# A change to a kernel

A Trainium2 kernel in raw Bass. Each change is traced through the code before it is run; then its result is given, and at the end why.

## The inputs

From the reference program:

~~~python
kernel_name = 'mk_flamingo_gated_d1_seqx_r4_e6f380'
~~~

The reference program's inputs, by name, type and shape:

~~~text
x: float32 [8, 512, 256]
ctx_1024: float32 [8, 512, 256]
g_xattn: float32 [1]
g_ffn: float32 [1]
L0_xattn_igate_w: float32 [8, 768]
L0_xattn_igate_b: float32 [8]
L0_xattn_fgate_w: float32 [8, 768]
L0_xattn_fgate_b: float32 [8]
L0_xattn_ln_scale: float32 [256]
L0_ffn_w1: float32 [8, 704, 256]
L0_ffn_w2: float32 [8, 256, 704]
L0_ffn_w3: float32 [8, 704, 256]
L0_ffn_new_w1: float32 [1, 704, 256]
L0_ffn_new_w2: float32 [1, 256, 704]
L0_ffn_new_w3: float32 [1, 704, 256]
L0_ffn_gate_weight: float32 [8, 256]
L0_ffn_new_gate_weight: float32 [1, 256]
L0_ffn_gate_bias: float32 [1]
~~~

## The kernel

This version passes the check below. Parts that the changes do not touch are left out, as marked.

~~~python
from collections import namedtuple
from contextlib import ExitStack
import concourse.bass as bass
from concourse import mybir
ALU = mybir.AluOpType
ACT = mybir.ActivationFunctionType
AX = mybir.AxisListType
F32 = mybir.dt.float32
BF16 = mybir.dt.bfloat16
I32 = mybir.dt.int32
U32 = mybir.dt.uint32
P = 128
NB, S, D, NH = 8, 512, 256, 8
DH = D // NH
DV = DH + 1
NC = S // P
NT = NB * NC
BH = NB * NH
TOK = NB * S
NE, HID, TOPK = 9, 704, 2
KD = D // P
HG = 4
NM = 6
HREM = HID - 5 * P
W13 = KD * 2 * HID
W2C = NM * D
WE = W13 + W2C
WALL = NE * WE
WCH = WALL // NT
SLOT = 256
SIZE = (512, 256, 128, 64)
CAP = (9, 9, 9, 10)
NL = len(SIZE)
BASE = tuple(sum(s * c for s, c in zip(SIZE[:l], CAP[:l])) for l in range(NL))
FIRST = tuple(sum(CAP[:l]) for l in range(NL))
CUTS = (-SIZE[0],) + SIZE[1:] + tuple(-s for s in SIZE[:-1])
NSET = sum(CAP)
# ... lines 38 to 44 stand in the diff
NEG = -1e30
def build(nc, x, kv, wgate, fib, lnrow, gsc, wroute, rbias, wts, out):
    with ExitStack() as ctx:
        def sb(name, shape, dt=F32):
            return ctx.enter_context(nc.sbuf_tensor(name, shape, dt))
        def sem(name):
            return ctx.enter_context(nc.semaphore(name))
# ... lines 52 to 56 left out
        y_d = dram("y_d", [TOK, YW], F32)
        bank = ctx.enter_context(nc.psum_tensor("bank", [P, 8, 512], F32))
# ... lines 59 to 62 left out
        identf = sb("identf", [P, P]); identb = sb("identb", [P, P], BF16)
# ... lines 64 to 70 left out
        wr = sb("wr", [P, KD, NE]); rb = sb("rb", [P, NE])
# ... lines 72 to 76 left out
        yT = [sb(f"yT{w}", [P, KD, P]) for w in range(2)]; lg = sb("lg", [P, NT, NE])
        attn_ctx = ExitStack()
        def attn(name, shape, dt=F32):
            return attn_ctx.enter_context(nc.sbuf_tensor(name, shape, dt))
# ... lines 81 to 89 left out
        def late(name, shape, dt=F32):
            return late_ctx.enter_context(nc.sbuf_tensor(name, shape, dt))
# ... lines 92 to 100 left out
        def early(name, shape, dt=F32):
            return early_ctx.enter_context(nc.sbuf_tensor(name, shape, dt))
# ... lines 103 to 112 left out
        s_iota = sem("s_iota"); s_const = sem("s_const"); s_small = sem("s_small"); s_tanh = sem("s_tanh")
        s_set = sem("s_set"); s_set1 = sem("s_set1"); s_wz = sem("s_wz"); s_mz = sem("s_mz"); s_sel = sem("s_sel"); s_wwin = sem("s_wwin"); s_lsg = sem("s_lsg")
        a_x = [sem(f"a_x{n}") for n in range(NB)]; a_k = [sem(f"a_k{n}") for n in range(NB)]
        a_st = sem("a_st"); a_mv = sem("a_mv"); a_lv = sem("a_lv"); a_rs = sem("a_rs"); a_q = sem("a_q")
        a_tr = sem("a_tr"); a_qt = sem("a_qt"); a_gp = sem("a_gp")
        g_act = sem("g_act"); g_pl = sem("g_pl"); g_dve = sem("g_dve"); g_am = sem("g_am"); g_col = sem("g_col")
        g_dec = sem("g_dec"); g_e = sem("g_e"); s_dec = sem("s_dec"); g_cols = sem("g_cols")
        b_kv = [sem(f"b_kv{w}") for w in range(2)]
        b_am = [sem(f"b_am{w}") for w in range(2)]; b_e = [sem(f"b_e{w}") for w in range(2)]; b_qe = sem("b_qe")
        b_dl = sem("b_dl"); b_s = sem("b_s"); b_D = sem("b_D"); b_C = sem("b_C")
        b_kw = sem("b_kw"); b_uz = sem("b_uz"); b_st = sem("b_st")
        b_h = sem("b_h"); b_n = sem("b_n"); b_ho = sem("b_ho")
        b_Ch = sem("b_Ch"); b_Cl = sem("b_Cl"); b_vh = sem("b_vh"); b_vl = sem("b_vl")
        w_in = [sem(f"w_in{w}") for w in range(2)]; w_hi = sem("w_hi"); w_lo = sem("w_lo")
        w_out = [sem(f"w_out{w}") for w in range(2)]
        c_x = [sem(f"c_x{w}") for w in range(2)]; c_st2 = sem("c_st2"); c_mv2 = sem("c_mv2"); c_st3 = sem("c_st3"); c_mv3 = sem("c_mv3")
        c_nb = sem("c_nb"); c_lv = sem("c_lv"); c_rs = sem("c_rs"); c_xa = sem("c_xa"); c_xn = sem("c_xn"); c_x2 = sem("c_x2"); c_y = sem("c_y"); c_yT = sem("c_yT"); c_yc = sem("c_yc")
        c_lp = sem("c_lp"); c_lg = sem("c_lg"); c_x2o = [sem(f"c_x2o{c}") for c in range(NC)]; c_yo = [sem(f"c_yo{c}") for c in range(NC)]
        s_pace = sem("s_pace")
        def fence(eng):
            eng.sem_inc(s_pace, 1)
        def ge(eng, sem, val):
            if isinstance(val, int):
                if val > 0:
                    eng.wait_ge(sem, val)
                return
            eng.wait_ge(sem, val)
            if eng.engine in (nc.sync.engine, nc.gpsimd.engine):
                fence(eng)
# ... lines 142 to 242 left out
        GATES = bank[:, 4, :]
# ... lines 244 to 246 left out
        def a_pe_gates(pe, p):
            pair = (ORDER[2 * p], ORDER[2 * p + 1])
            def tiles4(row, src, k, stop):
                for first, col0 in ((0, BH), (BH, 2 * BH)):
                    for n in pair:
                        o = col0 - n % 4 * NH
                        q = first + n // 4 * 32
                        mm = nc.tensor.matmul(GATES[q:q + 32, :], wwin[:, row, o:o + 32], src[:, n, :, k * P:(k + 1) * P],
# ... lines 255 to 261 left out
            for k in range(KD):
                mm = tiles4(k, qT, k, p == NB // 2 - 1 and k == KD - 1)
            mm.then_inc(a_gp, 1)
        def a_pe_turn(pe, i):
            for v in range(2):
                ge(pe, a_q, i * NC + (2 * v + 2))
                ge(pe, a_qt, i * 2 + (v - 3))
                for j in range(2):
                    for k in range(KD):
                        mm = nc.tensor.transpose(bank[:, 2 * (i % 2) + v, (2 * j + k) * P:(2 * j + k + 1) * P],
# ... lines 272 to 300 left out
        def g_pe_all(pe):
            pe.wait_ge(g_act, 7)
            for k, src in enumerate((gw, gn)):
                for c in range(NC):
                    mm = nc.tensor.transpose(bank[:, 2 + k, c * BH:(c + 1) * BH], src[:, c * P:(c + 1) * P],
# ... lines 306 to 368 left out
        UO = 2 * P
        LG0 = 2 * P
# ... lines 371 to 408 left out
        def w_pool(pool, n):
# ... lines 410 to 413 left out
            for i in range(3):
                cols = slice(i * third, (i + 1) * third)
                ins = nc.gpsimd.tensor_tensor(whl[w][:, 1, cols], wst[w][:, cols], whl[w][:, 0, cols], ALU.subtract)
            ins.then_inc(w_lo, 1)
        def b_s_pe(pe, t):
# ... lines 419 to 421 left out
            for g in range(2):
                for j in range(HG):
                    rows = slice(DH * j, DH * (j + 1))
                    mm = nc.tensor.matmul(bank[:, 4 + j, g * P:(g + 1) * P], kT[rows, b, c, g * P:(g + 1) * P],
                                          qT[rows, b, c, g * P:(g + 1) * P], start=True, stop=True)
            if t and c:
                u = t - 1
                ge(pe, b_kw, states(u) + 1)
                for g in range(2):
                    for j in range(HG):
                        hd = g * HG + j
                        mm = nc.tensor.matmul(bank[DH * j:DH * (j + 1), 4 + g, UO + DV * j:UO + DV * (j + 1)],
# ... lines 434 to 447 left out
        def b_pv_pe(pe, t):
# ... lines 449 to 458 left out
            for g in range(2):
# ... lines 460 to 467 left out
                for j in range(HG):
                    mm = nc.tensor.matmul(hp[:, g, j, :], Cl[k][:, j * P:(j + 1) * P], vp[t % 2][:, 0, g * HG + j, :],
# ... lines 470 to 490 left out
        def b_kw_pool(pool, t):
            b, c = t // NC, t % NC
            if c < NC - 1:
# ... lines 494 to 496 left out
                nc.gpsimd.tensor_tensor(kw[t % 2][:, :].rearrange("p (h e) -> p h e", e=DH), vk,
                                        col[:, t, 0:NH].unsqueeze(2).to_broadcast([P, NH, DH]), ALU.mult).then_inc(b_kw, 1)
        def b_qe_pool(pool, t):
            b, c = t // NC, t % NC
            if c:
                ge(pool, b_e[b % 2], 16 * HG * (b // 2 + 1))
                ge(pool, b_h, t - 1)
                nc.gpsimd.tensor_tensor(qE[t % 2][:, :].rearrange("p (g s) -> p g s", g=2),
                                        qT[:, b, c, :].rearrange("p (g s) -> p g s", g=2),
                                        EB[b % 2][:, :, c * P:(c + 1) * P], ALU.mult).then_inc(b_qe, 1)
        def b_c_dve(dve, t):
            for g in range(2):
# ... lines 509 to 513 left out
                nc.vector.scalar_tensor_tensor(by4(Cm[t % 2][g][:, :]), bank[:, 4:8, g * P:(g + 1) * P], SCALE,
                                               by4(Dm[t % 2][g][:, :]), ALU.mult, ALU.mult).then_inc(b_C, 1)
# ... lines 516 to 521 left out
        def b_st_dve(dve, t):
            V = nc.vector
            b, c = t // NC, t % NC
            if c < NC - 1:
# ... lines 526 to 528 left out
                if c == 0:
                    V.tensor_copy(St[0][:, :, :], ub).then_inc(b_st, 1)
                else:
                    if t == 1:
                        ge(dve, s_dec, 16 * HG)
                    for g in range(2):
                        ins = V.scalar_tensor_tensor(St[c % 2][:, g, :], St[1 - c % 2][:, g, :], dec[:, b, g, c:c + 1],
                                                     ub[:, g, :], ALU.mult, ALU.add)
                    ins.then_inc(b_st, 1)
        def b_h_dve(dve, t):
# ... lines 539 to 545 left out
            V.scalar_tensor_tensor(byg(n2[:, :]), x, N_EPS, byg(n1[:, :]), ALU.add, ALU.max).then_inc(b_n, 1)
            ge(dve, b_n, t * 3 + 2)
            V.reciprocal(n3[:, :], n2[:, :]).then_inc(b_n, 1)
            ge(dve, b_n, t * 3 + 3)
            ge(dve, c_xn, t - 3)
            V.tensor_tensor(h[:, c, :].rearrange("p (g h e) -> p g h e", g=2, e=DH), hp[:, :, :, 0:DH],
                            byg(n3[:, :]).unsqueeze(3).to_broadcast([P, 2, HG, DH]), ALU.mult).then_inc(b_ho, 1)
# ... lines 553 to 578 left out
        def c_nb_dve(dve, t):
# ... lines 580 to 586 left out
            nc.vector.scalar_tensor_tensor(nb[:, r, lo:hi], mv[:, r, lo:hi, 0], -1.0, rs[:, r, lo:hi], ALU.mult, ALU.mult).then_inc(c_nb, 1)
        def c_hn_act(act, t):
# ... lines 589 to 592 left out
            nc.scalar.activation(x2[:, c, :], h[:, c, :], ACT.Identity, bias=nb[:, c, 0:1], scale=rs[:, c, 0:1]).then_inc(c_xn, 1)
        def c_y_act(act, t):
# ... lines 595 to 599 left out
            nc.scalar.activation(y[:, c, :], x2[:, c, :], ACT.Identity, bias=nb[:, r, 1:2], scale=rs[:, r, 1:2]).then_inc(c_y, 1)
        def c_rs_act(act, t):
# ... lines 602 to 604 left out
            ge(act, c_mv3, t - 1)
            ge(act, c_xn, t - 3)
            ge(act, c_y, t - 5)
# ... lines 608 to 621 stand in the diff
            ge(pool, c_xn, t + 1)
            G.tensor_tensor(x2[:, c, :], x2[:, c, :], lsg[:, :], ALU.mult).then_inc(c_xa, 1)
            ge(pool, c_xa, t + 1)
            ge(pool, c_x[b % 2], 16 * (b // 2) + 16)
# ... lines 626 to 641 stand in the diff
            if 0 <= t < NT:
                b_pv_pe(pe, t)
            if 1 <= t + 2 < NT:
# ... lines 645 to 655 stand in the diff
                c_y_act(act, t - 3)
            if 1 <= t + 2 < NT:
# ... lines 658 to 664 stand in the diff
            if 0 <= t < NT + 2:
                c_rs_act(act, t)
            if t in PIECE:
# ... lines 668 to 674 left out
        def slot_dve(dve, t):
# ... lines 676 to 680 left out
                c_stx_dve(dve, t - 2)
            if 0 <= t + 1 < NT - 1:
# ... lines 683 to 688 stand in the diff
                b_cl_dve(dve, t + 2)
        def slot_pool(pool, t):
# ... lines 691 to 712 left out
            if 0 <= t - 4 < NT:
                c_y_store(sp, t - 4)
# ... lines 715 to 721 stand in the diff
        ends4 = sb("ends4", [P, NL, NE]); beg4 = sb("beg4", [P, NL, NE]); thr = sb("thr", [P, NL - 1, NE]); jmp = sb("jmp", [P, NL - 1, NE])
        off = sb("off", [P, NE]); setp = sb("setp", [P, 1]); held = sb("held", [P, NL, NE]); sid = sb("sid", [P, 1])
        sdg = sb("sdg", [P, NSET], BF16); past = sb("past", [P, NL - 1, NE, NT])
        pk = sb("pk", [P, 2, NE, NT]); pk1 = sb("pk1", [P, 2, NT]); pki = sb("pki", [P, 2, NT], I32)
        qki = sb("qki", [P, 2, NT], I32); qk = sb("qk", [P, 2, NT]); rk = sb("rk", [P, 2, NT])
        eoff = sb("eoff", [1, NSET], I32)
        rkb = sb("rkb", [P, 2, NT], BF16); qkb = sb("qkb", [P, 2, NT], BF16)
# ... lines 729 to 735 stand in the diff
        PARTS = ((0, NT - 8), (NT - 8, NT))
        NTOP = 13
        def r_score_dve(dve, i):
            V = nc.vector
            a, z = PARTS[i]
            dve.wait_ge(c_lg, z // NC)
            V.tensor_tensor(zr[:, a:z, :], lg[:, a:z, :], rb[:, :].unsqueeze(1).to_broadcast([P, z - a, NE]), ALU.add).then_inc(r_act, 1)
        def r_score_act(act, i):
# ... lines 744 to 773 stand in the diff
            def step(ins):
                n[0] += 1
# ... lines 776 to 793 stand in the diff
            step(V.tensor_tensor(Cx[:, :, :].rearrange("p e t -> p (e t)"), Ci[:, :, :].rearrange("p e t -> p (e t)"), totp,
                                 ALU.subtract))
            first = Cx[:, :, 0]
            V.scalar_tensor_tensor(nei[:, :], Ci[:, :, NT - 1], 63.0, first, ALU.add, ALU.subtract)
            step(V.tensor_tensor(pos[:, :, :].rearrange("p e t -> p (e t)"), bank[:, 0, 0:NE * NT],
                                 Cx[:, :, :].rearrange("p e t -> p (e t)"), ALU.add))
# ... lines 800 to 809 left out
            V.scalar_tensor_tensor(held[:, :, :], ends4[:, :, :], setp[:, 0:1], turn[:, :, :], ALU.is_le, ALU.mult)
            step(V.tensor_tensor(past[:, :, :, :], pos[:, :, :].unsqueeze(1).to_broadcast([P, NL - 1, NE, NT]),
                                 thr[:, :, :].unsqueeze(3).to_broadcast([P, NL - 1, NE, NT]), ALU.is_ge))
            V.tensor_tensor(jmp[:, :, :], beg4[:, 1:, :], ends4[:, 0:NL - 1, :], ALU.subtract)
            V.tensor_tensor(off[:, :], beg4[:, 0, :], first, ALU.subtract)
            step(V.tensor_reduce(sid[:, :], held[:, :, :].rearrange("p l e -> p (l e)"), AX.X, ALU.add))
# ... lines 816 to 826 stand in the diff
            step(V.tensor_copy(qkb[:, :, :], qki[:, :, :]))
            step(V.scalar_tensor_tensor(rkb[:, :, :], qk[:, :, :], -float(P), pk1[:, :, :], ALU.mult, ALU.add))
            for w in range(2):
# ... lines 830 to 838 stand in the diff
            V = nc.vector
            w, t0 = i % 2, i * NC
            ge(dve, r_qv, i - 1)
            V.tensor_tensor(Qe[w][:, :, :, :], rowjb[:, 0:NQ].unsqueeze(1).unsqueeze(1).to_broadcast([P, 2, NC, NQ]),
                            qkb[:, :, t0:t0 + NC].unsqueeze(3).to_broadcast([P, 2, NC, NQ]), ALU.is_equal).then_inc(r_Q, 1)
            ge(dve, r_mm, i - 1)
            V.tensor_tensor(R_[w][:, :, :, :], rowjb[:, :].unsqueeze(1).unsqueeze(1).to_broadcast([P, 2, NC, P]),
                            rkb[:, :, t0:t0 + NC].unsqueeze(3).to_broadcast([P, 2, NC, P]), ALU.is_equal).then_inc(r_R, 1)
        def r_onehot_act(act, i):
# ... lines 848 to 852 left out
            for t in range(NC):
                ins = nc.scalar.activation(Qv[w][:, :, t, 1, :], Qe[w][:, :, t, :], ACT.Copy, scale=float(t0 + t))
            ins.then_inc(r_qv, 1)
        def r_onehot_pe(pe, i):
# ... lines 857 to 859 left out
            for k in range(2):
                for t in range(NC):
                    mm = nc.tensor.matmul(bank[:, 2, 0:2 * NQ], R_[w][:, k, t, :], Qv[w][:, k, t, :, :].rearrange("p v q -> p (v q)"),
                                          start=(i == 0 and k == 0 and t == 0), stop=(i == NB - 1 and k == 1 and t == NC - 1))
            mm.then_inc(r_mm, 1)
        def r_tab_dve(dve):
            V = nc.vector
            dve.wait_ge(r_mm, NB)
            V.tensor_copy(tB[:, :], bank[:, 2, 0:NQ]).then_inc(r_tab, 1)
# ... lines 869 to 883 stand in the diff
                col = (BASE[l] + SIZE[l] * i) // P
                least = l == NL - 1
                for half in range(max(SIZE[l] // SLOT, 1)):
                    pn = min(SIZE[l], P)
                    tiles = [(NQ + i // 2 if least and i % 2 else col + 2 * half + j, 0, pn) for j in range(max(min(SIZE[l], SLOT) // P, 1))]
# ... lines 889 to 892 left out
        SL = slots()
        NS, LAG = len(SL), 6
        last = {sl.set: s for s, sl in enumerate(SL)}
        small = lambda s: SL[s].n < P
        done = lambda s: SL[s].n0 + len(SL[s].groups)
        landed = lambda s, w=None: sum(16 * len(SL[u].tiles) for u in range(s + 1) if w in (None, u % 3))
        turned = lambda s: [u for u in ([], [2, 3])[s] if u < NS] if s < 2 else [u for u in (s + 2,) if u < NS]
        SM = P // 2
        w13 = [sb(f"w13_{w}", [P, 2, W13], BF16) for w in range(W3)]
        w2_ = [sb(f"w2_{w}", [P, 2, W2C], BF16) for w in range(W3)]
        xg = [sb(f"xg{w}", [P, 2, YW]) for w in range(3)]
        xh = [sb(f"xh{w}", [P, KD, SLOT], BF16) for w in range(2)]
        xl = [sb(f"xl{w}", [P, KD, SLOT], BF16) for w in range(2)]
        hh = [sb(f"hh{w}", [P, NM, SLOT], BF16) for w in range(2)]
# ... lines 907 to 919 stand in the diff
            if n >= W3:
                ge(sp, f_l1, done(last[n - W3]))
            sp.dma_start(w13[n % W3][:, :, :], w_d[:, :, bass.ds(e, W13)]).then_inc(f_w1[n % W3], 16)
        def f_w2_sync(sp, n):
            e = sp.value_load(eoff[0:1, KIND[n]:KIND[n] + 1], min_val=0, max_val=(NE - 1) * WE)
            if n >= W3:
                ge(sp, f_y, last[n - W3] + 1)
            sp.dma_start(w2_[n % W3][:, :, :], w_d[:, :, bass.ds(e + W13, W2C)]).then_inc(f_w2[n % W3], 16)
        def f_gather(pool, s):
            ge(pool, f_T, s - 2)
            ge(pool, f_cwt, s - 2)
            for j, (c, a, z) in enumerate(SL[s].tiles):
                nc.gpsimd.indirect_dma_start(xg[s % 3][a:z, j, :], None, y_d,
# ... lines 933 to 940 stand in the diff
        XT = lambda w: bank[:, w, :].rearrange("p (k t) -> p k t", k=KD)
        def f_T_pe(pe, s):
# ... lines 943 to 945 left out
            for j, (c, a, z) in enumerate(SL[s].tiles):
                for k in range(KD):
                    mm = nc.tensor.transpose(XT(w)[:, k, j * P:j * P + z - a], xg[s % 3][a:z, j, k * P:(k + 1) * P], identf[a:z, a:z])
            mm.then_inc(f_T, 1)
        def products(dst, pairs):
            for n, (l, r) in enumerate(pairs):
                mm = nc.tensor.matmul(dst, l, r, start=(n == 0), stop=(n == len(pairs) - 1))
            return mm
        def f_l1_pe(pe, s):
            sl, w = SL[s], s % 2
            N = sl.n
            wt = w13[sl.set % W3]
# ... lines 958 to 960 left out
            for g, group in enumerate(sl.groups):
                n = sl.n0 + g
                ge(pe, f_hf, n - 3)
                for i, m in enumerate(group):
                    for q in range(2 if m < NM - 1 else 1):
                        pairs = []
                        for k in range(KD):
                            c0 = k * 2 * HID + (2 * m + q) * P
                            H_, L_ = wt[:, 0, c0:c0 + P], wt[:, 1, c0:c0 + P]
                            pairs += [(H_, xh[w][:, k, 0:N]), (H_, xl[w][:, k, 0:N]), (L_, xh[w][:, k, 0:N])]
                        o = (3 * q + i) * SM if small(s) else q * SLOT
                        mm = products(bank[:, 2 + n % 4, o:o + N], pairs)
                mm.then_inc(f_l1, 1)
        def f_l2_pe(pe, s):
            sl, w = SL[s], s % 2
            wt = w2_[sl.set % W3]
            ge(pe, f_w2[sl.set % W3], (sl.set // W3) * 16 + 16)
            ge(pe, f_hh, done(s))
            ge(pe, f_hl, done(s))
            ge(pe, f_res, s - 1)
            for j in range(len(sl.tiles)):
                pairs = []
                toks = slice(j * P, j * P + min(P, sl.n))
                for m in range(NM):
                    c0 = m * D
                    hi = hh[w][:, m, toks]
                    pairs += [(hi, 0, c0), (hi, 1, c0)]
                    if m < NM - 1:
                        pairs.append((hl_[w][:, m, toks], 0, c0))
                if small(s):
                    for n, (l, v, c0) in enumerate(pairs):
                        for u in range(2):
                            mm = nc.tensor.matmul(bank[u * SM:(u + 1) * SM, 6 + w, 0:P], l, wt[:, v, c0 + u * P:c0 + (u + 1) * P],
# ... lines 994 to 1000 stand in the diff
            if s:
                ge(act, f_l1, done(s - 2) if s > 1 else 0)
            nc.scalar.copy(xh[w][:, :, 0:N], XT(w)[:, :, 0:N]).then_inc(f_xh, 1)
        def f_x_dve(dve, s):
            V = nc.vector
            w, N, nj = s % 2, SL[s].n, len(SL[s].tiles)
            a, z = SL[s].tiles[0][1:]
# ... lines 1008 to 1014 stand in the diff
                ge(dve, f_l1, done(s - 2))
            V.tensor_tensor(xl[w][:, :, 0:N], XT(w)[:, :, 0:N], xh[w][:, :, 0:N], ALU.subtract).then_inc(f_xl, 1)
        by3 = lambda t: t.rearrange("p (m t) -> p m t", t=SM)
        def f_h_act(act, s):
            sl, w = SL[s], s % 2
            N = sl.n
            def hi(g):
# ... lines 1022 to 1026 left out
                if not small(s):
                    K, m = (P if group[0] < NM - 1 else HREM), group[0]
                    ins = nc.scalar.copy(hh[w][0:K, m, 0:N], t[0:K, 0:N])
                elif g == 0:
                    ins = nc.scalar.copy(hh[w][:, 0:3, 0:N], by3(t[:, 0:3 * SM]))
                else:
                    nc.scalar.copy(hh[w][:, 3:5, 0:N], by3(t[:, 0:2 * SM]))
                    ins = nc.scalar.copy(hh[w][0:HREM, 5, 0:N], t[0:HREM, 2 * SM:3 * SM])
                ins.then_inc(f_hh, 1)
            for g, group in enumerate(sl.groups):
                n = sl.n0 + g
                K, W = (P, 3 * SM) if small(s) else ((P if group[0] < NM - 1 else HREM), N)
                ge(act, f_l1, n + 1)
                ge(act, f_hf, n - 1)
                nc.scalar.activation(sg[n % 2][0:K, 0:W], bank[0:K, 2 + n % 4, 0:W], ACT.Silu).then_inc(f_sg, 1)
# ... lines 1042 to 1044 left out
        def f_h_dve(dve, s):
            V = nc.vector
            sl, w = SL[s], s % 2
            N, nj = sl.n, len(sl.tiles)
            a, z = sl.tiles[0][1:]
            def lo(g):
# ... lines 1051 to 1055 left out
                last5 = lambda c: V.tensor_tensor(hh[w][HREM:P, 5, 0:N], t[0:HREM, c:c + N], hh[w][0:HREM, 5, 0:N], ALU.subtract)
                if small(s):
                    if g == 0:
                        ins = V.tensor_tensor(hl_[w][:, 0:3, 0:N], by3(t[:, 0:3 * SM]), hh[w][:, 0:3, 0:N], ALU.subtract)
                    else:
                        V.tensor_tensor(hl_[w][:, 3:5, 0:N], by3(t[:, 0:2 * SM]), hh[w][:, 3:5, 0:N], ALU.subtract)
                        ins = last5(2 * SM)
                elif group[0] < NM - 1:
                    m = group[0]
                    ins = V.tensor_tensor(hl_[w][:, m, 0:N], t[:, 0:N], hh[w][:, m, 0:N], ALU.subtract)
                else:
                    ins = last5(0)
                ins.then_inc(f_hl, 1)
            ge(dve, f_cwt, s + 1)
# ... lines 1070 to 1078 stand in the diff
                b, t, u = bank[:, 2 + n % 4, :], hf[n % 3], sg[n % 2]
                ge(dve, f_sg, n + 1)
                ge(dve, f_hl, n - 2)
                ge(dve, f_hh, n - 2)
                if small(s):
                    W = (3 if g == 0 else 2) * SM
                    ins = V.tensor_tensor(t[:, 0:W], u[:, 0:W], b[:, 3 * SM:3 * SM + W], ALU.mult)
                    if g:
                        ins = V.tensor_tensor(t[0:HREM, W:W + SM], u[0:HREM, W:W + SM], b[HREM:P, W:W + SM], ALU.mult)
                elif group[0] < NM - 1:
                    ins = V.tensor_tensor(t[:, 0:N], u[:, 0:N], b[:, SLOT:SLOT + N], ALU.mult)
                else:
                    ins = V.tensor_tensor(t[0:HREM, 0:N], u[0:HREM, 0:N], b[HREM:P, 0:N], ALU.mult)
                ins.then_inc(f_hf, 1)
                if g:
                    lo(g - 1)
            lo(len(sl.groups) - 1)
# ... lines 1096 to 1102 stand in the diff
                for u in range(2):
                    half = slice(u * SM, (u + 1) * SM)
                    ins = nc.vector.tensor_scalar(res[s % 3][a:z, 0, u * P:(u + 1) * P], bank[half, 6 + w, 0:P], cws[w][half, 0:1], None,
# ... lines 1106 to 1114 stand in the diff
            a_x_sync(sp, ORDER[0])
            a_x_sync(sp, ORDER[1])
            sp.dma_start(wg[:, :, :], wgate).then_inc(s_small, 16)
# ... lines 1118 to 1120 left out
            sp.dma_start(wr[:, :, :], wroute).then_inc(s_small, 16)
# ... lines 1122 to 1130 left out
            sp.dma_start(vb[0][:, :, :], v_v[:, 0:NC, D:D + NH * DV]).then_inc(b_kv[0], 16)
# ... lines 1132 to 1137 left out
            g_e_sync(sp)
            b_e_sync(sp, 0)
            for t in range(NT + 4):
# ... lines 1141 to 1150 stand in the diff
                f_w2_sync(sp, n)
            for n in range(W3, NSET + 1):
                if n < NSET:
# ... lines 1154 to 1157 left out
        def _(act):
# ... lines 1159 to 1169 left out
            b_vh_act(act, 0)
            w_hi_act(act, 2)
            w_store(act, 1)
# ... lines 1173 to 1182 stand in the diff
            f_x_act(act, 1)
            for s in range(NS):
                f_h_act(act, s)
# ... lines 1186 to 1188 left out
        def _(dve):
# ... lines 1190 to 1193 left out
            for n in range(NB):
                a_qn_dve(dve, n)
                if n < NB - 2:
                    a_stats_dve(dve, n + 2)
            lsg_dve(dve)
# ... lines 1199 to 1207 stand in the diff
            f_x_dve(dve, 1)
            for s in range(NS):
# ... lines 1210 to 1217 stand in the diff
            consts_pool(pool)
            sets_pool(pool)
# ... lines 1220 to 1225 left out
            b_kw_pool(pool, 0)
            for n in range(2, NAHEAD):
# ... lines 1228 to 1240 stand in the diff
        @block.tensor
        def _(pe):
            pe.wait_ge(s_const, NCONST)
            a_pe_bias(pe)
            for p in range(NB // 2):
# ... lines 1246 to 1253 left out
            pe.wait_ge(r_mb, 1)
            mb = Mb[:, :, :].rearrange("p e t -> p (e t)")
            nc.tensor.matmul(bank[:, 0, 0:NE * NT], upperb[:, :], mb, start=True, stop=True).then_inc(r_rk, 1)
            nc.tensor.matmul(bank[:, 1, 0:NE * NT], onesb[:, :], mb, start=True, stop=True).then_inc(r_rk, 1)
            pe.wait_ge(r_dg, 1)
            nc.tensor.matmul(bank[:, 4, 0:NSET], onesb[:, :], sdg[:, :], start=True, stop=True).then_inc(r_id, 1)
            for i in range(NB):
                r_onehot_pe(pe, i)
            for i in range(14):
                nc.tensor.matmul(bank[:, 5, :], identb[:, :], maskb[:, :].unsqueeze(1).to_broadcast([P, HG, P]),
                                 start=True, stop=True)
            f_T_pe(pe, 0)
            f_T_pe(pe, 1)
            for s in range(NS):
# ... lines 1268 to 1275 stand in the diff
    import numpy as np
    a = {k: np.asarray(v) for k, v in i.items()}
    x = a['x'].reshape(TOK, D)
    ctx = a['ctx_1024'].reshape(NT, P, D)
    kT = ctx.transpose(0, 2, 1).reshape(NT, KD, P, P).transpose(0, 2, 1, 3).reshape(NT, P, D)
# ... lines 1281 to 1317 left out
~~~

## The check

Each version is built for the chip and then run in the instruction-level simulator with its race detector on. The run must end, and the outputs must be finite and agree with the reference within bounds. A version can fail by a data race, a semaphore race, a deadlock, NaN or inf, wrong values, a read of memory that it has not written, or a refusal by the build. The simulator fills memory that was never written with NaN and refuses most reads of bytes that still belong to an earlier tile.

## Change 1, to the kernel above

~~~diff
--- before.py
+++ after.py
@@ -38,7 +38,7 @@
 NQ = sum(s * c for s, c in zip(SIZE, CAP)) // P
 W3 = 3
 NAHEAD = 3
-YW = D + 16
+YW = D + 2 * NE
 SKIP = 8192.0
 LN_EPS, N_EPS, TOP_EPS = 1e-5, 1e-6, 1e-20
 SCALE = float(1.0 / DH ** 0.5)
@@ -608,14 +608,18 @@
             nc.scalar.activation(lv[:, r, lo:hi], mv[:, r, lo:hi, 1], ACT.Ln, bias=eps_c[:, 0:1]).then_inc(c_lv, 1)
             ge(act, c_lv, t + 1)
             nc.scalar.activation(rs[:, r, lo:hi], lv[:, r, lo:hi], ACT.Exp, scale=-0.5).then_inc(c_rs, 1)
+        def turned_y(t):
+            return bank[:, 3 if t < NT - NC else 4 + t % NC, 0:KD * P]
+        def logits(b, c=0, n=NC):
+            first = (LG0 if b < NB - 1 else 0) + c * NE
+            return bank[:, 3 if b < NB - 1 else 0, first:first + n * NE]
         def c_yc_act(act, t):
             ge(act, c_yT, t + 1)
             ge(act, c_lp, t - 1)
-            nc.scalar.copy(yT[t % 2][:, :, :].rearrange("p k t -> p (k t)"), bank[:, 3, 0:KD * P]).then_inc(c_yc, 1)
+            nc.scalar.copy(yT[t % 2][:, :, :].rearrange("p k t -> p (k t)"), turned_y(t)).then_inc(c_yc, 1)
         def c_lg_act(act, b):
             ge(act, c_lp, NC * (b + 1))
-            nc.scalar.copy(lg[:, b * NC:(b + 1) * NC, :].rearrange("p c e -> p (c e)"),
-                           bank[:, 3, LG0:LG0 + NC * NE]).then_inc(c_lg, 1)
+            nc.scalar.copy(lg[:, b * NC:(b + 1) * NC, :].rearrange("p c e -> p (c e)"), logits(b)).then_inc(c_lg, 1)
         def c_pool(pool, t):
             G = nc.gpsimd
             b, c = t // NC, t % NC
@@ -626,16 +630,23 @@
             G.tensor_tensor(x2[:, c, :], x2[:, c, :], xc[b % 2][:, c, :], ALU.add).then_inc(c_x2, 1)
         def c_T_pe(pe, t):
             ge(pe, c_y, t + 1)
-            ge(pe, c_yc, t)
+            if t < NT - NC:
+                ge(pe, c_yc, t)
+            else:
+                ge(pe, b_C, 2 * NT)
+                ge(pe, b_st, 3 * NB)
             for k in range(KD):
-                mm = nc.tensor.transpose(bank[:, 3, k * P:(k + 1) * P], y[:, t % NC, k * P:(k + 1) * P], identf[:, :])
+                mm = nc.tensor.transpose(turned_y(t)[:, k * P:(k + 1) * P], y[:, t % NC, k * P:(k + 1) * P], identf[:, :])
             mm.then_inc(c_yT, 1)
         def c_lg_pe(pe, t):
             b, c = t // NC, t % NC
             ge(pe, c_yc, t + 1)
-            ge(pe, c_lg, b)
+            if b < NB - 1:
+                ge(pe, c_lg, b)
+            else:
+                ge(pe, b_D, 2 * NT)
             for k in range(KD):
-                mm = nc.tensor.matmul(bank[:, 3, LG0 + c * NE:LG0 + (c + 1) * NE], yT[t % 2][:, k, :], wr[:, k, :],
+                mm = nc.tensor.matmul(logits(b, c, 1), yT[t % 2][:, k, :], wr[:, k, :],
                                       start=(k == 0), stop=(k == KD - 1))
             mm.then_inc(c_lp, 1)
         def slot_pe(pe, t):
@@ -645,11 +656,15 @@
                 b_s_pe(pe, t + 2)
             if 1 <= t + 3 < NT:
                 b_dl_pe(pe, t + 3)
+            if t >= NT and t - 4 < NT:
+                c_T_pe(pe, t - 4)
             if 0 <= t - 5 < NT:
                 c_lg_pe(pe, t - 5)
-            if 0 <= t - 4 < NT:
+            if 0 <= t - 4 < NT and t < NT:
                 c_T_pe(pe, t - 4)
         def slot_act(act, t):
+            if t >= NT and t - 5 < NT:
+                c_yc_act(act, t - 5)
             if 0 <= t - 1 < NT:
                 c_hn_act(act, t - 1)
             if 0 <= t - 3 < NT:
@@ -658,7 +673,7 @@
                 b_exp_act(act, t + 2)
             if 1 <= t + 1 < NT:
                 b_vh_act(act, t + 1)
-            if 0 <= t - 5 < NT:
+            if 0 <= t - 5 < NT and t < NT:
                 c_yc_act(act, t - 5)
             if t >= 9 and (t - 9) % NC == 0:
                 c_lg_act(act, (t - 9) // NC)
@@ -683,6 +698,10 @@
                 b_st_dve(dve, t + 1)
             if 0 <= t + 2 < NT:
                 b_c_dve(dve, t + 2)
+            if t == NT:
+                r_max_dve(dve, 0, 0)
+            if t == NT + 1:
+                r_mark_dve(dve, 0, 0)
             if 0 <= t < NT + 2:
                 c_nb_dve(dve, t)
             if 0 <= t + 2 < NT:
@@ -715,7 +734,7 @@
         zr = sb("zr", [P, NT, NE]); s2 = sb("s2", [P, NT, NE]); V1 = sb("V1", [P, 2, NT]); W1 = sb("W1", [P, 2, NT]); er = sb("er", [P, NT, NE]); sc = sb("sc", [P, NT, NE]); sr = sb("sr", [P, NT, NE])
         den = sb("den", [P, NT]); rd = sb("rd", [P, NT]); ck = sb("ck", [P, 2, NT]);
         Mk = sb("Mk", [P, 2, NE, NT]); Mb = sb("Mb", [P, NE, NT], BF16)
-        cwm = sb("cwm", [P, 2, NT, NE]); cw16 = sb("cw16", [P, NT, 16])
+        cwk = sb("cwk", [P, NT, 2, NE])
         Ci = sb("Ci", [P, NE, NT]); Cx = sb("Cx", [P, NE, NT]); pos = sb("pos", [P, NE, NT])
         pos2 = sb("pos2", [P, NE, NT])
         nei = sb("nei", [P, NE], I32); li = sb("li", [P, 2 * NL - 1, NE], I32); lf7 = sb("lf7", [P, 2 * NL - 1, NE])
@@ -729,7 +748,7 @@
         R_ = [sb(f"R{w}", [P, 2, NC, P], BF16) for w in range(2)]; Qe = [sb(f"Qe{w}", [P, 2, NC, NQ], BF16) for w in range(2)]
         Qv = [sb(f"Qv{w}", [P, 2, NC, 2, NQ], BF16) for w in range(2)]; T1 = sb("T1", [P, NQ])
         TG = sb("TG", [P, NQ + CAP[-1] // 2], I32); TS = sb("TS", [P, NQ + CAP[-1] // 2], I32); TE = sb("TE", [P, NSET, NE]); tA = sb("tA", [P, NQ]); tB = sb("tB", [P, NQ])
-        r_ch = sem("r_ch"); r_top = sem("r_top"); r_act = sem("r_act"); r_mb = sem("r_mb"); r_rk = sem("r_rk"); r_cw = sem("r_cw")
+        r_ch = sem("r_ch"); r_top = sem("r_top"); r_act = sem("r_act"); r_mb = sem("r_mb"); r_rk = sem("r_rk"); r_cw = sem("r_cw"); r_ck = sem("r_ck")
         r_cwo = sem("r_cwo"); r_eoff = sem("r_eoff"); r_R = sem("r_R"); r_Q = sem("r_Q"); r_mm = sem("r_mm")
         r_qv = sem("r_qv"); r_dg = sem("r_dg"); r_id = sem("r_id")
         r_tab = sem("r_tab")
@@ -744,30 +763,43 @@
             a, z = PARTS[i]
             act.wait_ge(r_act, 2 * i + 1)
             nc.scalar.activation(er[:, a:z, :], zr[:, a:z, :], ACT.Exp, scale=-1.0).then_inc(r_act, 1)
-        def r_choose_dve(dve, i):
+        def r_top_step(dve, ins, i, n):
+            ins.then_inc(r_top, 1)
+            dve.wait_ge(r_top, i * NTOP + n)
+        def r_wide(i, v):
+            return v.unsqueeze(2).to_broadcast([P, PARTS[i][1] - PARTS[i][0], NE])
+        def r_rev(i):
+            return revj[:, :].unsqueeze(1).to_broadcast([P, PARTS[i][1] - PARTS[i][0], NE])
+        def r_sigmoid_dve(dve, i):
             V = nc.vector
             a, z = PARTS[i]
-            n = z - a
-            done = [i * NTOP]
-            def step(ins):
-                done[0] += 1
-                ins.then_inc(r_top, 1)
-                dve.wait_ge(r_top, done[0])
-            rev = revj[:, :].unsqueeze(1).to_broadcast([P, n, NE])
-            per = lambda v: v.unsqueeze(2).to_broadcast([P, n, NE])
             dve.wait_ge(r_act, 2 * i + 2)
-            step(V.tensor_scalar(sr[:, a:z, :], er[:, a:z, :], 1.0, None, ALU.add))
-            step(V.reciprocal(sc[:, a:z, :], sr[:, a:z, :]))
-            for k in range(2):
-                s = (sc, s2)[k][:, a:z, :]
-                step(V.tensor_reduce(V1[:, k, a:z], s, AX.X, ALU.max))
-                step(V.tensor_tensor(sr[:, a:z, :], s, per(V1[:, k, a:z]), ALU.is_equal))
-                step(V.tensor_tensor(er[:, a:z, :], sr[:, a:z, :], rev, ALU.mult))
-                step(V.tensor_reduce(W1[:, k, a:z], er[:, a:z, :], AX.X, ALU.max))
-                mk = Mk[:, k, :, a:z].rearrange("p e t -> p t e")
-                step(V.tensor_tensor(mk, per(W1[:, k, a:z]), rev, ALU.is_equal))
-                if k == 0:
-                    step(V.scalar_tensor_tensor(s2[:, a:z, :], mk, -4.0, s, ALU.mult, ALU.add))
+            r_top_step(dve, V.tensor_scalar(sr[:, a:z, :], er[:, a:z, :], 1.0, None, ALU.add), i, 1)
+            r_top_step(dve, V.reciprocal(sc[:, a:z, :], sr[:, a:z, :]), i, 2)
+        def r_max_dve(dve, i, k):
+            V = nc.vector
+            a, z = PARTS[i]
+            s = (sc, s2)[k][:, a:z, :]
+            r_top_step(dve, V.tensor_reduce(V1[:, k, a:z], s, AX.X, ALU.max), i, 6 * k + 3)
+            r_top_step(dve, V.tensor_tensor(sr[:, a:z, :], s, r_wide(i, V1[:, k, a:z]), ALU.is_equal), i, 6 * k + 4)
+        def r_first_dve(dve, i, k):
+            V = nc.vector
+            a, z = PARTS[i]
+            r_top_step(dve, V.tensor_tensor(er[:, a:z, :], sr[:, a:z, :], r_rev(i), ALU.mult), i, 6 * k + 5)
+            r_top_step(dve, V.tensor_reduce(W1[:, k, a:z], er[:, a:z, :], AX.X, ALU.max), i, 6 * k + 6)
+        def r_mark_dve(dve, i, k):
+            V = nc.vector
+            a, z = PARTS[i]
+            mk = Mk[:, k, :, a:z].rearrange("p e t -> p t e")
+            r_top_step(dve, V.tensor_tensor(mk, r_wide(i, W1[:, k, a:z]), r_rev(i), ALU.is_equal), i, 6 * k + 7)
+            if k == 0:
+                r_top_step(dve, V.scalar_tensor_tensor(s2[:, a:z, :], mk, -4.0, sc[:, a:z, :], ALU.mult, ALU.add), i, 8)
+        def r_cw_act(act):
+            act.wait_ge(r_ck, 1)
+            for t in range(NT):
+                for k in range(2):
+                    ins = nc.scalar.activation(cwk[:, t, k, :], Mk[:, k, :, t], ACT.Identity, scale=ck[:, k, t:t + 1])
+            ins.then_inc(r_cw, 1)
         def r_dve(dve):
             V = nc.vector
             n = [0]
@@ -776,18 +808,17 @@
                 ins.then_inc(r_ch, 1)
                 dve.wait_ge(r_ch, n[0])
             r_score_dve(dve, 1)
-            r_choose_dve(dve, 1)
+            r_sigmoid_dve(dve, 1)
+            for k in range(2):
+                r_max_dve(dve, 1, k)
+                r_first_dve(dve, 1, k)
+                r_mark_dve(dve, 1, k)
             dve.wait_ge(r_top, 2 * NTOP)
+            V.tensor_tensor(Mb[:, :, :], Mk[:, 0, :, :], Mk[:, 1, :, :], ALU.add).then_inc(r_mb, 1)
             step(V.scalar_tensor_tensor(den[:, :], V1[:, 0, :], TOP_EPS, V1[:, 1, :], ALU.add, ALU.add))
             step(V.reciprocal(rd[:, :], den[:, :]))
-            step(V.scalar_tensor_tensor(ck[:, :, :], V1[:, :, :], tg[:, 1:2], rd[:, :].unsqueeze(1).to_broadcast([P, 2, NT]),
-                                        ALU.mult, ALU.mult))
-            V.tensor_tensor(Mb[:, :, :], Mk[:, 0, :, :], Mk[:, 1, :, :], ALU.add).then_inc(r_mb, 1)
-            for k in range(2):
-                step(V.tensor_tensor(cwm[:, k, :, :], Mk[:, k, :, :].rearrange("p e t -> p t e"),
-                                     ck[:, k, :].unsqueeze(2).to_broadcast([P, NT, NE]), ALU.mult))
-            V.memset(cw16[:, :, NE:16], 0.0).then_inc(r_cw, 1)
-            V.tensor_tensor(cw16[:, :, 0:NE], cwm[:, 0, :, :], cwm[:, 1, :, :], ALU.add).then_inc(r_cw, 1)
+            V.scalar_tensor_tensor(ck[:, :, :], V1[:, :, :], tg[:, 1:2], rd[:, :].unsqueeze(1).to_broadcast([P, 2, NT]),
+                                   ALU.mult, ALU.mult).then_inc(r_ck, 1)
             dve.wait_ge(r_rk, 2)
             totp = bank[:, 1, 0:NE * NT]
             step(V.tensor_tensor_scan(Ci[:, :, :].rearrange("p e t -> p (e t)"), ones_row[:, 0:NE * NT], totp, 0.0, ALU.mult, ALU.add))
@@ -816,11 +847,12 @@
             V.tensor_scalar(sdg[:, :], identb[:, 0:NSET], sid[:, 0:1], None, ALU.mult).then_inc(r_dg, 1)
             V.tensor_tensor(pos2[:, :, :], pos[:, :, :], off[:, :].unsqueeze(2).to_broadcast([P, NE, NT]), ALU.add)
             step(V.tensor_tensor(past[:, :, :, :], past[:, :, :, :], jmp[:, :, :].unsqueeze(3).to_broadcast([P, NL - 1, NE, NT]), ALU.mult))
+            dve.wait_ge(r_id, 1)
+            V.tensor_scalar(eoff[:, :], bank[0:1, 4, 0:NSET], float(WE), None, ALU.mult).then_inc(r_eoff, 1)
             for l in range(NL - 1):
                 step(V.tensor_tensor(pos2[:, :, :], pos2[:, :, :], past[:, l, :, :], ALU.add))
-            for k in range(2):
-                step(V.tensor_tensor(pk[:, k, :, :], Mk[:, k, :, :], pos2[:, :, :], ALU.mult))
-                step(V.tensor_reduce(pk1[:, k, :], pk[:, k, :, :].rearrange("p e t -> p t e"), AX.X, ALU.add))
+            step(V.tensor_tensor(pk[:, :, :, :], Mk[:, :, :, :], pos2[:, :, :].unsqueeze(1).to_broadcast([P, 2, NE, NT]), ALU.mult))
+            step(V.tensor_reduce(pk1[:, :, :], pk[:, :, :, :].rearrange("p k e t -> p k t e"), AX.X, ALU.add))
             step(V.tensor_copy(pki[:, :, :], pk1[:, :, :]))
             step(V.tensor_scalar(qki[:, :, :], pki[:, :, :], 7, None, ALU.arith_shift_right))
             step(V.tensor_copy(qk[:, :, :], qki[:, :, :]))
@@ -830,9 +862,6 @@
                 dve.wait_ge(w_out[w], 16 * NT // 2)
             for i in range(NB):
                 r_onehot_dve(dve, i)
-                if i == 0:
-                    dve.wait_ge(r_id, 1)
-                    V.tensor_scalar(eoff[:, :], bank[0:1, 4, 0:NSET], float(WE), None, ALU.mult).then_inc(r_eoff, 1)
             V.tensor_tensor(TE[:, :, :], bank[:, 4, 0:NSET].unsqueeze(2).to_broadcast([P, NSET, NE]),
                             rowj[:, 0:NE].unsqueeze(1).to_broadcast([P, NSET, NE]), ALU.is_equal).then_inc(r_tab, 1)
         def r_onehot_dve(dve, i):
@@ -869,15 +898,15 @@
             dve.wait_ge(r_tab, 2)
             V.scalar_tensor_tensor(T1[:, :], bank[:, 2, NQ:2 * NQ], float(P), tB[:, :], ALU.mult, ALU.add).then_inc(r_tab, 1)
             dve.wait_ge(r_tab, 3)
+            odd = slice(NQ - CAP[-1] // 2, NQ)
+            V.tensor_scalar(TG[:, 0:NQ], T1[:, :], -1.0, 0.0, ALU.add, ALU.max).then_inc(r_tab, 1)
+            V.tensor_scalar(TG[0:SIZE[-1], NQ:], T1[SIZE[-1]:P, odd], -1.0, 0.0, ALU.add, ALU.max).then_inc(r_tab, 1)
             V.tensor_scalar(tA[:, :], T1[:, :], 0.0, SKIP, ALU.is_equal, ALU.mult).then_inc(r_tab, 1)
-            V.tensor_scalar(TG[:, 0:NQ], T1[:, :], -1.0, 0.0, ALU.add, ALU.max).then_inc(r_tab, 1)
-            odd = slice(NQ - CAP[-1] // 2, NQ)
-            V.tensor_scalar(TG[0:SIZE[-1], NQ:], T1[SIZE[-1]:P, odd], -1.0, 0.0, ALU.add, ALU.max).then_inc(r_tab, 1)
             dve.wait_ge(r_tab, 6)
             V.scalar_tensor_tensor(TS[:, 0:NQ], T1[:, :], -1.0, tA[:, :], ALU.add, ALU.add).then_inc(r_tab, 1)
             V.scalar_tensor_tensor(TS[0:SIZE[-1], NQ:], T1[SIZE[-1]:P, odd], -1.0, tA[SIZE[-1]:P, odd], ALU.add, ALU.add).then_inc(r_tab, 1)
         Slot = namedtuple("Slot", "set kind n tiles groups n0")
-        SEQ = [(3, 0)] + [(l, i + (l == 3)) for i in range(CAP[0]) for l in range(4)]
+        SEQ = [(3, 0)] + [(l, i + (l == 3)) for i in range(CAP[0]) for l in ((0, 1, 2, 3) if i < CAP[0] - 1 else (0, 2, 3, 1))]
         def slots():
             made, n0 = [], 0
             for n, (l, i) in enumerate(SEQ):
@@ -907,13 +936,13 @@
         hl_ = [sb(f"hlo{w}", [P, NM, SLOT], BF16) for w in range(2)]
         sg = [sb(f"sg{w}", [P, SLOT]) for w in range(2)]
         hf = [sb(f"hf{w}", [P, SLOT]) for w in range(3)]
-        cwt = [sb(f"cwt{w}", [P, 2, NE]) for w in range(2)]
+        cwt = [sb(f"cwt{w}", [P, 2, 2, NE]) for w in range(2)]
         cws = [sb(f"cws{w}", [P, 2]) for w in range(2)]
         res = [sb(f"res{w}", [P, 2, D]) for w in range(3)]
         f_w1 = [sem(f"f_w1{w}") for w in range(W3)]; f_w2 = [sem(f"f_w2{w}") for w in range(W3)]; f_xg = [sem(f"f_xg{w}") for w in range(3)]
         f_T = sem("f_T"); f_xh = sem("f_xh"); f_xl = sem("f_xl"); f_l1 = sem("f_l1"); f_sg = sem("f_sg")
         f_hf = sem("f_hf"); f_hh = sem("f_hh"); f_hl = sem("f_hl"); f_y = sem("f_y"); f_cwt = sem("f_cwt")
-        f_cws = sem("f_cws"); f_res = sem("f_res"); f_out = sem("f_out")
+        f_cws = sem("f_cws"); f_yl = sem("f_yl"); f_rl = sem("f_rl"); f_res = sem("f_res"); f_out = sem("f_out")
         KIND = {sl.set: sl.kind for sl in SL}
         def f_w1_sync(sp, n):
             e = sp.value_load(eoff[0:1, KIND[n]:KIND[n] + 1], min_val=0, max_val=(NE - 1) * WE)
@@ -933,8 +962,11 @@
                                              bass.IndirectOffsetOnAxis(ap=TG[a:z, c:c + 1], axis=0)).then_inc(f_xg[s % 3], 16)
         def f_scatter(pool, s):
             ge(pool, f_out, landed(s - 1))
-            ge(pool, f_res, s + 1)
+            if s < NS - 1:
+                ge(pool, f_res, s + 1)
             for j, (c, a, z) in enumerate(SL[s].tiles):
+                if s == NS - 1:
+                    ge(pool, f_rl, j + 1)
                 nc.gpsimd.indirect_dma_start(out, bass.IndirectOffsetOnAxis(ap=TS[a:z, c:c + 1], axis=0),
                                              res[s % 3][a:z, j, :], None, bounds_check=TOK - 1, oob_is_err=False,
                                              compute_op=ALU.add).then_inc(f_out, 16)
@@ -994,7 +1026,10 @@
                                                   start=(n == 0), stop=(n == len(pairs) - 1))
                 else:
                     mm = products(bank[:, 6 + w, j * D:(j + 1) * D], [(l, wt[:, v, c0:c0 + D]) for l, v, c0 in pairs])
-            mm.then_inc(f_y, 1)
+                if s == NS - 1:
+                    mm.then_inc(f_yl, 1)
+            if s < NS - 1:
+                mm.then_inc(f_y, 1)
         def f_x_act(act, s):
             w, N = s % 2, SL[s].n
             ge(act, f_T, s + 1)
@@ -1008,7 +1043,8 @@
             k = SL[s].kind
             ge(dve, f_xg[s % 3], landed(s, s % 3))
             ge(dve, f_cws, s - 1)
-            V.tensor_tensor(cwt[w][a:z, 0:nj, :], xg[s % 3][a:z, 0:nj, D:D + NE], TE[a:z, k:k + 1, :].to_broadcast([z - a, nj, NE]),
+            V.tensor_tensor(cwt[w][a:z, 0:nj, :, :], xg[s % 3][a:z, 0:nj, D:YW].rearrange("p j (k e) -> p j k e", k=2),
+                            TE[a:z, k:k + 1, :].unsqueeze(1).to_broadcast([z - a, nj, 2, NE]),
                             ALU.mult).then_inc(f_cwt, 1)
             ge(dve, f_xh, s + 1)
             if s > 1:
@@ -1070,9 +1106,9 @@
             ge(dve, f_res, s - 1)
             if small(s):
                 for u in range(2):
-                    ins = V.tensor_reduce(cws[w][u * SM:(u + 1) * SM, 0:1], cwt[w][a:z, 0:1, :], AX.X, ALU.add)
+                    ins = V.tensor_reduce(cws[w][u * SM:(u + 1) * SM, 0:1], cwt[w][a:z, 0:1, :, :].rearrange("p j k e -> p j (k e)"), AX.X, ALU.add)
             else:
-                ins = V.tensor_reduce(cws[w][:, 0:nj], cwt[w][:, 0:nj, :], AX.X, ALU.add)
+                ins = V.tensor_reduce(cws[w][:, 0:nj], cwt[w][:, 0:nj, :, :].rearrange("p j k e -> p j (k e)"), AX.X, ALU.add)
             ins.then_inc(f_cws, 1)
             for g, group in enumerate(sl.groups):
                 n = sl.n0 + g
@@ -1096,7 +1132,8 @@
         def f_e_dve(dve, s):
             sl, w = SL[s], s % 2
             a, z = sl.tiles[0][1:]
-            ge(dve, f_y, s + 1)
+            if s < NS - 1:
+                ge(dve, f_y, s + 1)
             ge(dve, f_cws, s + 1)
             ge(dve, f_out, landed(s - 3))
             if small(s):
@@ -1106,9 +1143,14 @@
                                                   ALU.mult)
             else:
                 for j in range(len(sl.tiles)):
+                    if s == NS - 1:
+                        ge(dve, f_yl, j + 1)
                     ins = nc.vector.tensor_scalar(res[s % 3][:, j, :], bank[:, 6 + w, j * D:(j + 1) * D], cws[w][:, j:j + 1], None,
                                                   ALU.mult)
-            ins.then_inc(f_res, 1)
+                    if s == NS - 1:
+                        ins.then_inc(f_rl, 1)
+            if s < NS - 1:
+                ins.then_inc(f_res, 1)
         block = ctx.enter_context(nc.Block())
         @block.sync
         def _(sp):
@@ -1141,10 +1183,10 @@
                 slot_sync(sp, t)
             for w in range(2):
                 sp.wait_ge(w_out[w], 16 * NT // 2)
-            sp.wait_ge(r_cw, 2)
+            sp.wait_ge(r_cw, 1)
             for c in range(NC):
                 sp.wait_ge(c_yo[c], 16 * NB)
-            sp.dma_start(y_d[:, D:YW].rearrange("(t p) e -> p t e", p=P), cw16[:, :, :]).then_inc(r_cwo, 16)
+            sp.dma_start(y_d[:, D:YW].rearrange("(t p) e -> p t e", p=P), cwk[:, :, :, :].rearrange("p t k e -> p t (k e)")).then_inc(r_cwo, 16)
             sp.wait_ge(r_eoff, 1)
             for n in range(W3):
                 f_w1_sync(sp, n)
@@ -1173,10 +1215,11 @@
             b_exp_act(act, 0)
             b_ch_act(act, 0)
             for t in range(-1, NT + 6):
+                if t == NT - 2:
+                    r_score_act(act, 0)
                 slot_act(act, t)
-                if t == NT:
-                    r_score_act(act, 0)
             r_score_act(act, 1)
+            r_cw_act(act)
             for i in range(NB):
                 r_onehot_act(act, i)
             f_x_act(act, 0)
@@ -1199,9 +1242,14 @@
             g_dvef(dve)
             for t in range(-2, NT + 3):
                 slot_dve(dve, t)
+                if t == NT - 3:
+                    r_score_dve(dve, 0)
+                if t == NT - 2:
+                    r_sigmoid_dve(dve, 0)
                 if t == NT:
-                    r_score_dve(dve, 0)
-            r_choose_dve(dve, 0)
+                    r_first_dve(dve, 0, 0)
+            for part in (r_max_dve, r_first_dve, r_mark_dve):
+                part(dve, 0, 1)
             r_dve(dve)
             r_tab_dve(dve)
             f_x_dve(dve, 0)
@@ -1210,8 +1258,10 @@
                 f_h_dve(dve, s)
                 for u in turned(s):
                     f_x_dve(dve, u)
-                if s:
+                if 0 < s < NS - 1:
                     f_e_dve(dve, s - 1)
+                if s == NS - 2:
+                    f_e_dve(dve, s)
             f_e_dve(dve, NS - 1)
         @block.gpsimd
         def _(pool):
@@ -1228,13 +1278,15 @@
                 w_pool(pool, n)
             for t in range(-1, NT + 1):
                 slot_pool(pool, t)
-            pool.wait_ge(r_tab, 8)
+            pool.wait_ge(r_tab, 5)
             pool.wait_ge(r_cwo, 16)
             for c in range(NC):
                 pool.wait_ge(c_x2o[c], 16 * NB)
             for s in range(NS + LAG):
                 if s < NS:
                     f_gather(pool, s)
+                if s == LAG:
+                    pool.wait_ge(r_tab, 8)
                 if s >= LAG:
                     f_scatter(pool, s - LAG)
             pool.wait_ge(f_out, landed(NS - 1))
@@ -1268,8 +1320,10 @@
                 f_l1_pe(pe, s)
                 for u in turned(s):
                     f_T_pe(pe, u)
-                if s:
+                if 0 < s < NS - 1:
                     f_l2_pe(pe, s - 1)
+                if s == NS - 2:
+                    f_l2_pe(pe, s)
             f_l2_pe(pe, NS - 1)
 _IN = ['x', 'kv', 'wgate', 'fib', 'lnrow', 'gsc', 'wroute', 'rbias', 'wts']
 def layout(i):
~~~

### Trace

1. Hunks in order.
- `YW` goes from 272 to 274; `y_d` and `xg` rows follow.
- `turned_y`/`logits`: the last batch (t 28 to 31) turns into banks 4 to 7, columns 0:256; its logits go to bank 0, columns 0:36.
- `c_T_pe`, `c_lg_pe`: new waits on `b_C`, `b_st`, `b_D`.
- `slot_pe`, `slot_act`: reordered for t >= NT.
- `slot_dve` and the dve/act loops: part 0 of the routing starts at slots NT-3 to NT+1; `r_choose_dve` is split.
- `cwm`/`cw16` become `cwk`, written by ACT (`r_cw_act`, sem `r_ck`); SP waits `r_cw` 1.
- `eoff` moves up; the `pk` loop becomes one pair of instructions.
- `TG` comes before `tA`; pool waits `r_tab` 5, then 8 at `s == LAG`.
- `SEQ`: the last round is 0, 2, 3, 1.
- `cwt` gains an axis.
- The last slot uses `f_yl`/`f_rl` per tile, in PE, DVE and pool.
- `f_l2_pe`/`f_e_dve` of NS-2 move one iteration earlier.

2. Space. `cwm` 2304 B and `cw16` 2048 B leave; `cwk` takes 32*18*4 = 2304 B. `cwt` adds 144 B, `xg` 48 B. The total falls, so it closes.

3. Last batch on PE. Can the four turns collide with scores in banks 4 to 7? `ge(pe, b_C, 2 * NT)` is 64; `b_c_dve` increments once per g, two per t, so 64 covers t = 31. `b_st` rises once per t with c < 3: 24 = 3*NB, covering the reads of `ub`. Both come from DVE slot 29, and `c_T_pe(28)` is in PE slot 32. Closed.

4. Progress in the tail. ACT slot 33 begins with `c_yc_act(28)`, needing `c_yT` 29 from PE slot 32, which needs `c_y` 29 from ACT slot 31. PE slot 32 then runs `c_lg_pe(27)`, needing `c_yc` 28 from ACT slot 32, which needs the turn of PE slot 31. ACT slot 36 needs turn 31 of PE slot 35, which needs `c_y` 32 of ACT slot 34. ACT slot 37 copies `logits(7)` after `c_lp` 32. No cycle. `b_D` is incremented in lines left out; two per t matches the two `Dm[t % 2][g]` tiles, but the count is not printed.

5. Are the logits in bank 0 overwritten by the rank matmul? That waits on `r_mb`, which follows `r_score_dve(1)`, which waits `c_lg` 8. Closed. Within bank 0 each `start=True` clears bits only, so earlier c keep their data, as the Trainium skill states for `first_mm`.

6. Routing part 0. `PARTS[0]` is (0, 24): `c_lg` >= 6 comes from ACT slot 29, and DVE waits after its slot 29. ACT waits `r_act` 1 before slot 30; DVE waits 2 after slot 30. Steps number 1, 2, then 3 to 8, then 9 to 13: 13 = `NTOP`. Part 1 starts at 13 and its last wait is 26. The k = 0 mark reads `sc`, as before. Whether `zr`, `sr` and `er` overlay attention buffers still live at slot 29 depends on where the allocation contexts close, in lines left out.

7. Weights of the routing. `ck` ends in `r_ck`, and DVE waited `r_top` 26 before it, so `Mk` is complete for ACT. `cwk[:, t, k, :]` gets `Mk[:, k, :, t]` scaled by a [P,1] operand, legal on ScalarE. All 64 writes precede the increment on the last; the queue is strict FIFO. All 18 columns of every row are written before the DMA, so nothing unwritten reaches the gather.

8. `eoff`: DVE issues `sdg` with `r_dg`, PE answers `r_id`, DVE reads bank 4. No cycle. It now precedes the `w_out` waits, but its neighbours `rk`'s group and `rkb` lie around it, and `qk` and `rkb` are written before those waits too. `pk` with `pos2` broadcast over k has three free dims, like `Qe`; the reduce gives [P, 2, NT] into `pk1`. Closed.

9. `r_tab`: TE 1, tB 2, T1 3, TG 4 and 5, tA 6, TS 7 and 8, all from DVE. Pool at 5 has both `TG` writes; the first scatter is at s = 6 after 8. Closed.

10. `SEQ` has 1 + 36 = 37 entries = `NSET`. The last set is l = 1: size 256, one slot, n = 256, two tiles of 128. So slot NS-1 is not small, and the branches with `f_yl`/`f_rl` are the ones taken.

11. Reorder at NS-2. `f_l2_pe(NS-2)` needs `f_hh` and `f_hl` at done(NS-2), both from the NS-2 bodies on ACT and DVE, which need `f_l1_pe(NS-2)` and nothing later of PE. DVE `f_e_dve(NS-2)` waits `f_y` NS-1, then `f_out` landed(NS-5), supplied by scatters needing `f_res` NS-4. No cycle. Waits on `f_res` and `f_y` for the last slot are skipped, and `f_l2_pe(NS-1)` asks `f_res` NS-2 only.

12. Last slot, per tile. PE writes `bank[:, 6 + w, j * D:(j + 1) * D]` with D = 256: j = 0 is columns 0:256 and j = 1 is columns 256:512 of one 2 KiB bank, all 128 partitions. After j = 0, `mm.then_inc(f_yl, 1)` fires and PE goes straight on; inside the j loop there is no wait. DVE waits `f_yl` 1 and then reads `bank[:, 6 + w, 0:256]`. Is the read ordered against the j = 1 matmuls? Nothing in `f_l2_pe` waits on `f_rl`, so no.

13. Does it overlap in time? j = 1 has 17 products (12 plus 5) of 256 columns. DVE has finished `f_h_dve(NS-1)`, since `f_hl` done was needed for l2, and `f_e_dve(NS-2)` was moved earlier. DVE therefore sits at `f_yl` 1 and reads while PE writes the other half of the bank. The bytes are disjoint, but the Trainium skill's PSUM page says that a TensorE write and a VectorE read in the same bank and quadrant raise `PSUM_COLLISION`, even at disjoint columns, and asks for guards by bank. The old code had `f_y` after both tiles.

14. Does another wait order them indirectly? `f_cws` and `f_out` come from before the last l2, so they do not. This is a bank conflict.

15. Operands of `cwt`: `xg[..., D:YW]` splits 18 into 2 by 9, `TE` broadcasts to [z-a, nj, 2, 9], same start partitions. Legal.

16. Weighing. The bank conflict in the last slot stands on every natural schedule: PE writes tile 1 of bank 6 + w while DVE reads tile 0. The possible overlay in step 6 would also be a race, but rests on lines left out. No deadlock, build fault or wrong value was found before it. The forecast is a race report for the PSUM bank, provided that the detector works by bank.

Verdict before the run: it fails with a data race (chance of passing: 22 in 100).

### Result

The version failed with a data race.

~~~text
PsumBankConflict: PSUM bank conflict (core 0): DVE READ(bank) and the earlier PE WRITE(bank) both use PSUM bank 7, partitions 0-31, and nothing orders them: the earlier instruction is PE instruction #6331 and engine DVE is only synchronized with PE instructions through #6314.
Prior Instruction I-16898 :  PE Matmult out=[dt.float32@bank_set+3840:[[4096, 128], [1, 256]]] in=[dt.bfloat16@w2_0_set+2816:[[3072, 128], [1, 256]], dt.bfloat16@hh1_set+1408:[[1536, 128], [1, 128]]] start_tensor_calc=False stop_tensor_calc=True tile_size=(128, 128) tile_position=(0, 0)  update:S[f_yl]++1
Current Instruction I-8076 : DVE TensorScalarPtr wait:S[f_yl]>=1 out=[dt.float32@res0_set:[[512, 128], [1, 256]]] in=[dt.float32@bank_set+3584:[[4096, 128], [1, 256]], dt.float32@cws1_set:[[2, 128], [1, 1]]] op0=AluOpType.mult reverse0=False op1=AluOpType.bypass reverse1=False apply_transpose=False is_tensor_scalar_addr=False is_scalar_tensor_tensor=False is_tensor_tensor_scan=False negate_second_output=False  update:S[f_rl]++1
~~~

## Trying a fix

Steps 12 to 14 found this. The DVE read waits only `f_yl` 1, through PE #6314; PE #6331 is the final j = 1 product, in the other half of bank 7. The repair gives that tile bank 6, after `f_res` shows slot NS-2 read.

~~~diff
--- before.py
+++ after.py
@@ -1010,5 +1010,5 @@
             ge(pe, f_hh, done(s))
             ge(pe, f_hl, done(s))
-            ge(pe, f_res, s - 1)
+            ge(pe, f_res, s - 1 if s < NS - 1 else s)
             for j in range(len(sl.tiles)):
                 pairs = []
@@ -1026,5 +1026,5 @@
                                                   start=(n == 0), stop=(n == len(pairs) - 1))
                 else:
-                    mm = products(bank[:, 6 + w, j * D:(j + 1) * D], [(l, wt[:, v, c0:c0 + D]) for l, v, c0 in pairs])
+                    mm = products(bank[:, 6 + (w + j * (s == NS - 1)) % 2, j * D:(j + 1) * D], [(l, wt[:, v, c0:c0 + D]) for l, v, c0 in pairs])
                 if s == NS - 1:
                     mm.then_inc(f_yl, 1)
@@ -1146,5 +1146,5 @@
                     if s == NS - 1:
                         ge(dve, f_yl, j + 1)
-                    ins = nc.vector.tensor_scalar(res[s % 3][:, j, :], bank[:, 6 + w, j * D:(j + 1) * D], cws[w][:, j:j + 1], None,
+                    ins = nc.vector.tensor_scalar(res[s % 3][:, j, :], bank[:, 6 + (w + j * (s == NS - 1)) % 2, j * D:(j + 1) * D], cws[w][:, j:j + 1], None,
                                                   ALU.mult)
                     if s == NS - 1:
~~~

Tile 0 stays in bank 7 and tile 1 goes to bank 6, so the early DVE read shares no bank with PE. `f_res` reaches NS-1 in `f_e_dve(NS-2)`, which DVE runs before `f_h_dve(NS-1)`, so the raised wait makes no cycle. No space is added. The remaining risk is a hidden fault in the final `f_rl` scatters or in the values; it looks small. Chance of passing: 89 in 100.

The patched version passed the check.

The run confirms that the try's bank split satisfies this check; the patched version was not run on a chip. It cures the fault: DVE still starts tile 0 early, while PE writes the other bank. The raised `f_res` wait adds no real order, since `f_hl` at done(NS-1) already comes after `f_e_dve(NS-2)`. The cause's "waits only `f_yl` 1" holds among PE's semaphores; `f_cws` and `f_out` are waited on too. The wait was not tested alone.

## Why change 1 failed

The rule that decides is that two engines must be kept apart by PSUM bank and quadrant, not by bytes. It is in the simulator's report and on the Trainium skill's PSUM page. Before the change, one `f_y` after both tiles ordered the read. By that page a chip would be harmed when the two accesses overlap in time (error 1004, wrong data); that overlap was not run.

The trace in hindsight. The forecast was right, and by the real cause. Steps 12 and 13 decided it: step 12 found one bank and no wait between the tiles, and step 13 named the rule.

Step 13's "therefore sits at `f_yl` 1" is unproved, because DVE must first pass `ge(dve, f_out, landed(s - 3))`. Step 14's "come from before the last l2" has the same gap for `f_out`: nothing printed shows that landed(NS-4) is reached before PE starts the last l2. Its conclusion holds, since that count does not depend on tile 1. Overlap in time is therefore possible, not certain as step 16's "every natural schedule" suggests; the missing order is certain.

Step 6's overlay doubt and step 4's `b_D` count rested on left-out lines. The patched version leaves both places unchanged and passes, so the check found no fault there; a chip was not run.

To carry over. When one completion semaphore is split into per-tile increments so that DVE can start early, check whether the next tile's matmuls still write the PSUM bank being read. Disjoint columns of one bank and quadrant still conflict.
